# A change to a kernel

A Trainium2 kernel in raw Bass. Each change is traced through the code before it is run; then its result is given, and at the end why.

## The inputs

From the reference program:

~~~python
kernel_name = 'mk_prb_d1_jaxref_r8_b3a478'
_drawn_inputs = setup_inputs
def setup_inputs(seed: int=0):
    np.random.seed(seed)
    _w = jnp.asarray
    def _L0_attn_setup():
        import jax, jax.numpy as jnp
        import numpy as np
        B, N, D_MODEL, H, D_HEAD = (1, 256, 128, 16, 64)
        A0, A1, LIM = (1.0, 1.0, 1.0)
        def _fastmax_causal_p1(q, k, v):
            qn = jnp.max(jnp.linalg.norm(q, axis=-1), axis=-1)[..., None, None]
            kn = jnp.max(jnp.linalg.norm(k, axis=-1), axis=-1)[..., None, None]
            q = LIM * q / qn
            k = LIM * k / kn
            n = q.shape[2]
            kv = jnp.cumsum(k[..., :, None] * v[..., None, :], axis=2)
            num = A0 * jnp.cumsum(v, axis=2) + A1 * jnp.einsum('bhnd,bhnde->bhne', q, kv)
            ksum = jnp.cumsum(k, axis=2)
            den = A0 * jnp.arange(1, n + 1, dtype=q.dtype) + A1 * jnp.einsum('bhnd,bhnd->bhn', q, ksum)
            return num / den[..., None]
        key = jax.random.key(seed)
        ks = jax.random.split(key, 6)
        s = 1.0 / np.sqrt(D_MODEL).astype(np.float32)
        return {'X': jax.random.normal(ks[0], (B, N, D_MODEL), jnp.float32), 'Wq': jax.random.normal(ks[1], (H * D_HEAD, D_MODEL), jnp.float32) * s, 'Wk': jax.random.normal(ks[2], (H * D_HEAD, D_MODEL), jnp.float32) * s, 'Wv': jax.random.normal(ks[3], (H * D_HEAD, D_MODEL), jnp.float32) * s, 'Wo': jax.random.normal(ks[4], (D_MODEL, H * D_HEAD), jnp.float32) * s, 'bo': jnp.zeros((D_MODEL,), jnp.float32)}
    _L0_attn_in = _L0_attn_setup()
    def _L0_ffn_setup():
        import jax, jax.numpy as jnp
        import numpy as np
        NUM_EXPERTS = 8
        TOP_K = 2
        B, T, D, F = (4, 256, 128, 352)
        key = jax.random.key(seed)
        ks = jax.random.split(key, 5)
        return {'x': jax.random.normal(ks[0], (B, T, D), dtype=jnp.float32), 'router_w': jax.random.normal(ks[1], (D, NUM_EXPERTS), dtype=jnp.float32) * 0.02, 'gate_proj': jax.random.normal(ks[2], (NUM_EXPERTS, D, F), dtype=jnp.float32) * 0.02, 'up_proj': jax.random.normal(ks[3], (NUM_EXPERTS, D, F), dtype=jnp.float32) * 0.02, 'down_proj': jax.random.normal(ks[4], (NUM_EXPERTS, F, D), dtype=jnp.float32) * 0.02}
    _L0_ffn_in = _L0_ffn_setup()
    _d = {'L0_attn_X': _L0_attn_in['X'], 'L0_attn_Wq': _L0_attn_in['Wq'], 'L0_attn_Wk': _L0_attn_in['Wk'], 'L0_attn_Wv': _L0_attn_in['Wv'], 'L0_attn_Wo': _L0_attn_in['Wo'], 'L0_attn_bo': _L0_attn_in['bo'], 'L0_ffn_router_w': _L0_ffn_in['router_w'], 'L0_ffn_gate_proj': _L0_ffn_in['gate_proj'], 'L0_ffn_up_proj': _L0_ffn_in['up_proj'], 'L0_ffn_down_proj': _L0_ffn_in['down_proj']}
    _x0 = _d['L0_attn_X']
    _d['L0_attn_X'] = jax.random.normal(jax.random.fold_in(jax.random.key(seed), 1), (8, 1024, 128), dtype=_x0.dtype)
    del _x0
    return _d
def setup_inputs(seed=0):
    import zlib
    import numpy as np
    out = dict(_drawn_inputs(seed))
    spreads = {'L0_attn_bo': (0.0, 0.42)}
    factors = {'L0_ffn_router_w': 8.0,
     'L0_ffn_gate_proj': 8.0,
     'L0_ffn_up_proj': 8.0,
     'L0_ffn_down_proj': 8.0,
     'L0_attn_Wq': 8.0,
     'L0_attn_Wk': 8.0}
    for name, (base, spread) in spreads.items():
        noise = np.random.default_rng([zlib.crc32(name.encode()), seed]).standard_normal(out[name].shape)
        drawn = base * np.exp(spread * noise) if base else spread * noise
        out[name] = jnp.asarray(drawn.astype(out[name].dtype))
    for name, factor in factors.items():
        out[name] = (out[name] * factor).astype(out[name].dtype)
    return out
~~~

## The kernel

This version passes the check below. Parts that the changes do not touch are left out, as marked.

~~~python
import concourse.bass as bass
from concourse import mybir
from contextlib import ExitStack
B, N, D = 8, 1024, 128
H, DH = 16, 64
E, F = 8, 352
P = 128
C = B * N // P
CB = N // P
Q, HQ = 4, H // 4
U = 8
VE = D + 1
K2 = 2
TILES = K2 * C + E
SLOTS = (TILES + 2) * P
ROW = D + 4
DST, WGT = D, D + 1
SPARE = 2 * E + 1
RT = 8
OB = 4
FT = 3
AHEAD = 8
EPS = 1e-5
def build(nc, x, wq, wk, wv, wo, bo, rw, gate, up, down, out):
    f32, f32r, bf16 = mybir.dt.float32, mybir.dt.float32r, mybir.dt.bfloat16
    i32, u32 = mybir.dt.int32, mybir.dt.uint32
    ALU, ACT, AX = mybir.AluOpType, mybir.ActivationFunctionType, mybir.AxisListType
    xs_d = nc.dram_tensor("sorted_tokens", (SLOTS, ROW), f32, kind="Internal").ap()
    ys_d = nc.dram_tensor("expert_rows", (K2 * B * N + SPARE * P, D), f32, kind="Internal").ap()
    ctx = ExitStack()
    with ctx:
        at = [nc.sbuf_base]
        def place(name, shape, dt=f32, size=4):
            n = size
            for d in shape[1:]:
                n *= d
            t = nc.alloc_sbuf_tensor_at(name, shape, dt, offset=at[0])
            at[0] += -(-n // 32) * 32
            return t
        at[0] = -(-at[0] // 32) * 32
        xa = place("xa", [P, C + 3, D])
        rstd = place("rstd", [P, C + 3])
        nmr = place("nmr", [P, C + 3])
        nmr1 = place("nmr1", [P, C + 3])
        xn = place("xn", [P, 4, D])
        xTh, xTl = place("xTh", [P, 2, 2 * P], f32r), place("xTl", [P, 2, 2 * P], f32r)
        ident = place("ident", [P, P])
        causal = place("causal", [P, P])
        blank = place("blank", [P, SPARE, ROW])
        bob = place("bob", [P, D])
        Mf = place("Mf", [P, H, D])
        Mt = place("Mt", [P, 2, D])
        Wx = place("Wx", [P, H, VE])
        cc = place("cc", [P, B + 1, H])
        slot = place("slot", [P, C, K2], i32)
        meta = place("meta", [P, C, K2, 2])
        pad = place("pad", [P, E], i32)
        dump = place("dump", [P, 1], i32)
        tile_e = place("tile_e", [P, TILES + 3], i32)
        iot = place("iot", [P, TILES])
        endt = place("endt", [P, E])
        tef = place("tef", [P, TILES])
        sidx = place("sidx", [P, 2, K2], i32)
        pay = place("pay", [P, 2, K2, ROW])
        shared = at[0]
        WNh, WNl = place("WNh", [P, 2 * H * DH], f32r), place("WNl", [P, 2 * H * DH], f32r)
        rwf = place("rwf", [P, E])
        mv = place("mv", [P, C, 2])
        wmean = place("wmean", [P, 3, 8])
        t64 = place("t64", [P, 2, C])
        before = place("before", [P, P], bf16, 2)
        ones = place("ones", [P, P], bf16, 2)
        onesf = place("onesf", [P, P])
        Mt0 = place("Mt0", [P, 2, 2, D])
        WoT = place("WoT", [P, 8, D])
        xTf = place("xTf", [P, 2, P])
        wqn, wkn, wvn, won = (place(n, [P, 8, D]) for n in ("wqn", "wkn", "wvn", "won"))
        sq = place("sq", [P, 4, 512])
        ssq = place("ssq", [P, C, 2 * H])
        mx = place("mx", [P, B, 2 * H])
        mxa = place("mxa", [P, B, 2 * H])
        ra, rb = place("ra", [P, B, 2 * H]), place("rb", [P, B, 2 * H])
        L = place("L", [P, C, E])
        L2 = place("L2", [P, C, E])
        eqw = place("eqw", [P, C, E])
        oh = place("oh", [P, K2, C, E])
        ohb = place("ohb", [P, K2, C, E], bf16, 2)
        pre = place("pre", [P, K2 * C + 1, E])
# ... lines 89 to 95 left out
        iop = place("iop", [P, 1])
        padf = place("padf", [P, E])
        end1 = at[0]
        at[0] = shared
        Mh, Ml = zip(*((place(f"Mh{n}", [P, H, D], f32r), place(f"Ml{n}", [P, H, D], f32r)) for n in range(2)))
        uh, ul = place("uh", [P, U, 2, 2 * P], f32r), place("ul", [P, U, 2, 2 * P], f32r)
        Am = place("Am", [P, 2, HQ, P])
        Ah, Al = place("Ah", [P, Q, HQ, P], f32r), place("Al", [P, Q, HQ, P], f32r)
        xh, xl = place("xh", [P, 4, D], f32r), place("xl", [P, 4, D], f32r)
        zf = place("zf", [P, 2, HQ, P])
        Gf = place("Gf", [P, D])
        Gh, Gl = place("Gh", [P, 2, D], f32r), place("Gl", [P, 2, D], f32r)
        rden = place("rden", [P, Q, 2, 2])
        acc = place("acc", [P, 2, HQ, D])
        ysum = place("ysum", [P, 2, D])
        end2 = at[0]
        at[0] = shared
        guh, gul = place("guh", [P, E, 2, F], f32r), place("gul", [P, E, 2, F], f32r)
        xt = place("xt", [P, RT, ROW])
        xtTh, xtTl = place("xtTh", [P, 2, P], f32r), place("xtTl", [P, 2, P], f32r)
        wd = place("wd", [P, RT, 2])
        wdi = place("wdi", [P, RT], i32)
        sl = place("sl", [P, 2, F])
        act_ = place("act_", [P, 2, FT * P])
        aT = place("aT", [P, 2, FT, P])
        yt = place("yt", [P, RT, D])
        end3 = at[0]
        at[0] = shared
        er = place("er", [P, OB, K2, CB, D])
        ot = place("ot", [P, OB, CB, D])
        end4 = at[0]
        top = nc.sbuf_usable_end // 32 * 32 - 4 * E * (2 * F + FT * D)
        at[0] = top
        gu = place("gu", [P, E, 2, F])
        dn = place("dn", [P, E, FT, D])
        assert max(end1, end2, end3, end4) <= top and at[0] <= nc.sbuf_usable_end, (end1, end2, end3, end4, top)
        bank = [ctx.enter_context(nc.psum_tensor(f"bank{n}", [P, 512], f32)) for n in range(4)]
        ybank = [ctx.enter_context(nc.psum_tensor(f"ybank{n}", [P, 2, 512], f32)) for n in range(2)]
        bank += [ybank[n][:, m] for n in range(2) for m in range(2)]
        sems = {}
        def sem(name):
            sems[name] = ctx.enter_context(nc.semaphore(name))
            return sems[name]
        phase = sem("phase")
        s_pass = sem("s_pass")
        x_in, w_in, bo_in = [sem(f"x_in{n}") for n in range(8)], [sem(f"w_in{n}") for n in range(5)], sem("bo_in")
        s_ctr = sem("s_ctr")
        s_const, s_pool = sem("s_const"), sem("s_pool")
        s_tr, s_trh, s_trl = sem("s_tr"), sem("s_trh"), sem("s_trl")
        s_late, s_lateh, s_bs = sem("s_late"), sem("s_lateh"), sem("s_bs")
        s_stat, s_chain, s_rt, s_sqrt = sem("s_stat"), sem("s_chain"), sem("s_rt"), sem("s_sqrt")
        n_xn, n_xT, n_xTh, n_xTl = sem("n_xn"), sem("n_xT"), sem("n_xTh"), sem("n_xTl")
        n_qk, n_sq, n_red, n_lg, n_lc = sem("n_qk"), sem("n_sq"), sem("n_red"), sem("n_lg"), sem("n_lc")
        s_mx, s_all = sem("s_mx"), sem("s_all")
        r_oh, r_cnt = sem("r_oh"), sem("r_cnt")
        z_tail, z_out, c_xn, c_idx = sem("z_tail"), sem("z_out"), sem("c_xn"), sem("c_idx")
        c_out = [sem("c_out0"), sem("c_out1")]
        a_u, a_s, a_z, a_Y, a_G, a_xT = (sem(f"a_{n}") for n in ("u", "s", "z", "Y", "G", "xT"))
        e_uh, e_ul, e_Am, e_Ah, e_Al, e_z, e_r, e_Y, e_sum, e_y, e_G, e_Gs, e_xn, e_xh, e_xl, e_xTh, e_xTl, e_M = (
            sem(f"e_{n}") for n in ("uh", "ul", "Am", "Ah", "Al", "z", "r", "Y", "sum", "y", "G", "Gs",
                                    "xn", "xh", "xl", "xTh", "xTl", "M"))
        s_cc, s_pad = sem("s_cc"), sem("s_pad")
        s_Mt, s_Mh, s_gh, s_new, s_dummy = sem("s_Mt"), sem("s_Mh"), sem("s_gh"), sem("s_new"), sem("s_dummy")
        f_w, f_wh, f_wl = sem("f_w"), sem("f_wh"), sem("f_wl")
        f_dn, f_dz = sem("f_dn"), sem("f_dz")
        f_xt, f_sc = [sem(f"f_xt{n}") for n in range(RT)], [sem(f"f_sc{n}") for n in range(RT)]
        f_xT, f_xTh, f_xTl, f_wd, f_wi, f_g, f_u, f_sl, f_act, f_aT, f_aTc, f_y, f_yt = (
            sem(f"f_{n}") for n in
            ("xT", "xTh", "xTl", "wd", "wi", "g", "u", "sl", "act", "aT", "aTc", "y", "yt"))
        o_in, o_out = [sem(f"o_in{n}") for n in range(OB)], [sem(f"o_out{n}") for n in range(OB)]
        o_a, o_b = sem("o_a"), sem("o_b")
        f_ms = sem("f_ms")
        def ev(n, c, k=0):
            return n * (c + AHEAD) + k + 1
        def start_ahead(eng, *pairs, spare=0):
            for s, n in pairs:
                eng.sem_inc(s, n * AHEAD - spare)
        def barrier(eng, n):
            eng.drain().then_inc(phase, 1)
            eng.wait_ge(phase, 5 * n)
        JOBS = [("u", 0, 0), ("u", 0, 1), ("z", -1, 2), ("u", 0, 2), ("u", 0, 3), ("s", 0, 0),
                ("u", 0, 4), ("z", -1, 3), ("u", 0, 5), ("s", 0, 1),
                ("u", 0, 6), ("z", 0, 0), ("u", 0, 7), ("s", 0, 2), ("G", 0, 0),
                ("z", 0, 1), ("s", 0, 3), ("s", 1, 0), ("z", 0, 2),
                ("s", 1, 1), ("z", 0, 3), ("x", 2, 0), ("s", 1, 2), ("z", 1, 0), ("x", 3, 0), ("G", 1, 0),
                ("s", 1, 3), ("z", 1, 1)]
        FREED = {"u": (e_ul, U), "s": (e_Am, 4), "z": (e_z, 4), "G": (e_G, 1), "x": (e_xTl, 1)}
        def wide(kind, r, k=0):
            return bank[JOBS.index((kind, r, k)) % 4]
        def wait_wide(eng, p, kind, r, k=0):
            j = JOBS.index((kind, r, k)) - 4
            kind4, r4, k4 = JOBS[j]
            s, n = FREED[kind4]
            p4 = p if j >= 0 else p - 1
            eng.wait_ge(s, ev(n, p4 if kind4 == "u" else 2 * p4 + r4, k4))
        SETUP = [(t, n) for t in "qk" for n in range(2)]
        LATE = [("M", n) for n in range(4)] + [("o", n) for n in range(2)] + [("W", n) for n in range(4)]
        def heads_of(n):
            h0 = 8 * (n // 2) + n % 2
            return slice(h0, h0 + 7, 2)
        block = ctx.enter_context(nc.Block())
        @block.sync
        def _(sp):
# ... lines 199 to 205 left out
            sp.dma_start(rwf[:], rw).then_inc(w_in[4], 16)
            sp.dma_start(bob[:], bo.rearrange("(a d) -> a d", a=1).broadcast_to([P, D])).then_inc(bo_in, 16)
            sp.dma_start(gu[:, :, 0, :], gate.rearrange("e d f -> d e f")).then_inc(f_w, 16)
            sp.dma_start(gu[:, :, 1, :], up.rearrange("e d f -> d e f")).then_inc(f_w, 16)
            sp.wait_ge(f_dz, 1)
            for e in range(E):
                sp.dma_start(dn[:, e, 0:2, :], down[e, 0:256, :].rearrange("(t p) d -> p t d", p=P)).then_inc(f_dn, 16)
                sp.dma_start(dn[0:F - 256, e, 2, :], down[e, 256:F, :]).then_inc(f_dn, 16)
            sp.wait_ge(s_const, 7)
            sp.dma_start(xs_d[(K2 * C + 1) * P:SLOTS, :].rearrange("(t p) d -> p t d", p=P),
# ... lines 216 to 220 left out
            def load_tile(i, r):
                sp.dma_start(xt[:, r, :], xs_d[bass.ds((i + 1) * P, P), :]).then_inc(f_xt[r], 16)
            load_tile(0, 0)
            with sp.Fori(0, TILES // RT) as i4:
                for r in range(RT):
                    i = i4 * RT + r
# ... lines 227 to 240 left out
        def _(pool):
# ... lines 242 to 257 left out
            pool.affine_select(out=ident[:], in_=ident[:], compare_op=ALU.not_equal, fill=1.0,
                               base=0, pattern=[[-1, P]], channel_multiplier=1).then_inc(s_const, 1)
            pool.affine_select(out=causal[:], in_=causal[:], compare_op=ALU.is_ge, fill=0.0,
                               base=0, pattern=[[1, P]], channel_multiplier=-1).then_inc(s_const, 1)
            pool.affine_select(out=before[:], in_=before[:], compare_op=ALU.is_gt, fill=0.0,
                               base=0, pattern=[[1, P]], channel_multiplier=-1).then_inc(s_const, 1)
            pool.iota(ord8[:], pattern=[[-1, E]], base=E, channel_multiplier=0,
                      allow_small_or_imprecise_dtypes=True).then_inc(s_const, 1)
            pool.iota(iot[:], pattern=[[1, TILES]], base=0, channel_multiplier=0,
                      allow_small_or_imprecise_dtypes=True).then_inc(s_const, 1)
            pool.iota(iop[:], pattern=[[0, 1]], base=0, channel_multiplier=1,
# ... lines 269 to 275 left out
            for n in range(2):
                for r in range(RT):
                    pool.indirect_dma_start(ys_d, bass.IndirectOffsetOnAxis(ap=dump[:], axis=0),
                                            blank[:, 0, 0:D], None).then_inc(f_sc[r], 16)
                    pool.wait_ge(f_sc[r], 16 * (n + 1))
            pool.wait_ge(s_mx, 1)
            pool.partition_all_reduce(mxa[:].rearrange("p b h -> p (b h)"), mx[:].rearrange("p b h -> p (b h)"),
                                      P, bass.bass_isa.ReduceOp.max).then_inc(s_all, 1)
            def scale_M(b, bp, g):
                hs = bass.ds(2 * g, 2)
                pool.tensor_tensor(Mt[:], Mf[:, hs, :],
                                   cc[:, bass.ds(b, 1), hs].rearrange("p a h -> p (a h)").unsqueeze(2).broadcast_to([P, 2, D]),
                                   ALU.mult).then_inc(s_Mt, 1)
                pool.wait_ge(s_Mt, U * b + g + 1)
                pool.wait_ge(a_u, ev(U, 4 * b - 5, g))
                pool.sem_inc(s_pass, 1)
                pool.tensor_copy(Mh[bp][:, hs, :], Mt[:]).then_inc(s_Mh, 1)
                pool.wait_ge(s_Mh, U * b + g + 1)
                pool.tensor_tensor(Ml[bp][:, hs, :], Mt[:], Mh[bp][:, hs, :], ALU.subtract).then_inc(e_M, 1)
                pool.wait_ge(e_M, ev(U, b, g))
            def scatter(c, s):
                pool.wait_ge(c_xn, c + 1)
                pool.sem_inc(s_pass, 1)
                pool.tensor_copy(sidx[:, s, :], slot[:, bass.ds(c, 1), :].rearrange("p a k -> p (a k)")).then_inc(c_idx, 1)
                pool.tensor_copy(pay[:, s, :, D:D + 2], meta[:, bass.ds(c, 1)].rearrange("p a k m -> p (a k) m")).then_inc(c_idx, 1)
                pool.wait_ge(c_idx, 2 * c + 2)
                pool.sem_inc(s_pass, 1)
                for k in range(K2):
                    pool.indirect_dma_start(
                        xs_d, bass.IndirectOffsetOnAxis(ap=sidx[:, s, k:k + 1], axis=0),
                        pay[:, s, k, :], None).then_inc(c_out[s], 16)
            def scores_lo(c, q):
                pool.wait_ge(e_Ah, ev(4, c, q))
                pool.tensor_tensor(Al[:, q], Am[:, q % 2], Ah[:, q], ALU.subtract).then_inc(e_Al, 1)
            def x_lo(c, r):
                pool.wait_ge(e_xh, ev(1, c))
                pool.tensor_tensor(xl[:, r % 4], xn[:, r % 4], xh[:, r % 4], ALU.subtract).then_inc(e_xl, 1)
            def y_add(c, s):
                pool.wait_ge(e_y, ev(1, c - 1))
                pool.wait_ge(e_Y, ev(4, c, 3))
                pool.tensor_tensor(ysum[:], acc[:, s, 0:2], acc[:, s, 2:4], ALU.add).then_inc(e_sum, 1)
                pool.wait_ge(e_sum, AHEAD + c + 2)
                pool.tensor_tensor(xa[:, bass.ds(c + 1, 1), :].rearrange("p a d -> p (a d)"),
                                   ysum[:, 0], ysum[:, 1], ALU.add).then_inc(e_y, 1)
            def attend_pair(p, pr, b, bp, half):
                A = 2 * p
# ... lines 322 to 338 left out
            for g in range(U + 1):
                if g < U:
                    if g >= 2:
                        pool.wait_ge(e_M, ev(U, 0, g - 2))
                    pool.tensor_tensor(Mt0[:, g % 2], Mf[:, 2 * g:2 * g + 2, :],
                                       cc[:, 0, 2 * g:2 * g + 2].unsqueeze(2).broadcast_to([P, 2, D]),
                                       ALU.mult).then_inc(s_Mt, 1)
                if g > 0:
                    hs = slice(2 * g - 2, 2 * g)
                    pool.wait_ge(s_Mh, g)
                    pool.tensor_tensor(Ml[0][:, hs, :], Mt0[:, (g - 1) % 2], Mh[0][:, hs, :], ALU.subtract).then_inc(e_M, 1)
            pool.drain().then_inc(phase, 1)
            pool.wait_ge(s_pad, 1)
            pool.wait_ge(z_tail, 16)
            for e in range(E):
                pool.indirect_dma_start(xs_d, bass.IndirectOffsetOnAxis(ap=pad[:, e:e + 1], axis=0),
                                        blank[:, e, :], None).then_inc(z_out, 16)
            pool.wait_ge(phase, 5)
            for t, v in ((Al[:, 2:4].bitcast(f32), 0.0), (ul[:, 4:8, :, P:2 * P].bitcast(f32), 0.0), (zf[:, 1], 1.0)):
                pool.memset(t, v).then_inc(s_dummy, 1)
            x_lo(0, 0)
            x_lo(1, 1)
            pool.wait_ge(z_out, 16 * E)
            with pool.Fori(0, B // 2) as b2:
                for bp in range(2):
                    b = b2 * 2 + bp
                    with pool.Fori(0, CB // 4) as half:
                        for pr in range(2):
                            attend_pair(b * (CB // 2) + half * 2 + pr, pr, b, bp, half)
            y_add(C - 1, 1)
            for s in range(2):
                pool.wait_ge(c_out[s], 16 * K2 * (C // 2))
            barrier(pool, 2)
            pool.memset(act_[:], 0.0).then_inc(f_ms, 1)
            pool.memset(wd[:], 0.0).then_inc(f_ms, 1)
            pool.memset(aT[:], 0.0).then_inc(f_ms, 1)
            for e in range(E - 2, E):
                pool.wait_ge(f_wh, e - (E - 2) + 1)
                pool.tensor_tensor(gul[:, e], gu[:, e], guh[:, e], ALU.subtract).then_inc(f_wl, 1)
            with pool.Fori(0, TILES // RT) as i4:
                for r in range(RT):
                    i = i4 * RT + r
                    pool.wait_ge(f_sc[r], 16 * (i4 + 2))
                    pool.wait_ge(f_wd, ev(1, i))
                    pool.sem_inc(s_pass, 1)
                    pool.tensor_copy(wdi[:, r:r + 1], wd[:, r, 0:1]).then_inc(f_wi, 1)
                    pool.wait_ge(f_wi, ev(1, i))
                    pool.wait_ge(f_yt, ev(1, i))
                    pool.sem_inc(s_pass, 1)
                    pool.indirect_dma_start(ys_d, bass.IndirectOffsetOnAxis(ap=wdi[:, r:r + 1], axis=0),
                                            yt[:, r, :], None).then_inc(f_sc[r], 16)
            for r in range(RT):
                pool.wait_ge(f_sc[r], 16 * (TILES // RT + 2))
            barrier(pool, 3)
            with pool.Fori(0, B // OB) as b4:
                for s in range(OB):
                    pool.wait_ge(o_in[s], 16 * K2 * (b4 + 1))
                    pool.tensor_tensor(er[:, s, 0], er[:, s, 0], er[:, s, 1], ALU.add).then_inc(o_a, 1)
        @block.scalar
        def _(act):
            start_ahead(act, (n_xn, 1), (n_xTh, 1), (n_sq, 4), (e_uh, U), (e_Ah, 4),
                        (e_xn, 1), (e_xh, 1), (e_xTh, 1), (f_xTh, 1), (f_sl, 1))
            start_ahead(act, (e_z, 4), (f_yt, 1), spare=2)
            place_of = {"q": 0, "k": 1024}
# ... lines 403 to 410 left out
            def normalised(dst, c, shift):
                return act.activation(dst, xa[:, bass.ds(c + 1, 1), :].rearrange("p a d -> p (a d)"), ACT.Identity,
                                      scale=rstd[:, bass.ds(c + 1, 1)], bias=shift[:, bass.ds(c + 1, 1)])
            def xn_norms(c, s):
                act.wait_ge(n_xT, ev(1, c - 2))
                normalised(xn[:, s, 0:D], c, nmr).then_inc(n_xn, 1)
            def xT_norms(c, s):
                act.wait_ge(n_xT, ev(1, c))
                act.wait_ge(n_lg, ev(1, c - 2))
                act.activation(xTh[:, s, 0:P], bank[4 + s][:, 0:P], ACT.Copy)
                act.activation(xTf[:, s, :], bank[4 + s][:, 0:P], ACT.Copy).then_inc(n_xTh, 1)
# ... lines 422 to 434 left out
            def late_out(j):
                kind, n = LATE[j]
                act.wait_ge(s_late, j + 1)
                if kind == "o":
                    dst = WoT[:, 4 * n:4 * n + 4, :]
                else:
                    dst = Mf[:, heads_of(n), :] if kind == "M" else Wx[:, heads_of(n), 0:D]
                act.activation(dst, bank[j % 4][:].rearrange("p (h d) -> p h d", d=D), ACT.Copy).then_inc(s_lateh, 1)
# ... lines 443 to 454 left out
            def for_scatter(c, s, p):
                act.wait_ge(c_out[s], 16 * K2 * p)
                normalised(pay[:, s, 0, 0:D], c, nmr)
                normalised(pay[:, s, 1, 0:D], c, nmr).then_inc(c_xn, 1)
            def normalise(c, r):
                act.wait_ge(a_G, ev(1, c - 4))
                act.wait_ge(e_xl, ev(1, c - 4))
                normalised(xn[:, r % 4], c, nmr1).then_inc(e_xn, 1)
            def x_hi(c, r):
                act.wait_ge(e_xn, ev(1, c))
                act.wait_ge(a_z, ev(4, c - 4, 3))
                act.activation(xh[:, r % 4], xn[:, r % 4], ACT.Copy).then_inc(e_xh, 1)
            def transposed(c, r):
                act.wait_ge(a_xT, ev(1, c))
                act.activation(xTh[:, r // 2 % 2, P * (r % 2):P * (r % 2) + P], wide("x", 2 + r % 2)[:, 0:P],
                               ACT.Copy).then_inc(e_xTh, 1)
            def u_hi(p, g):
                act.wait_ge(a_u, ev(U, p, g))
                act.wait_ge(a_z, ev(4, 2 * p - 1, g // 2))
                act.activation(uh[:, g].rearrange("p h i -> p (h i)"), wide("u", 0, g)[:], ACT.Identity,
                               bias=1.0 / D).then_inc(e_uh, 1)
            def scores_hi(c, q):
                act.wait_ge(e_Am, ev(4, c, q))
                act.wait_ge(a_z, ev(4, c - 1, q))
                act.activation(Ah[:, q], Am[:, q % 2], ACT.Copy).then_inc(e_Ah, 1)
            def z_out_(c, r, q):
                act.wait_ge(a_z, ev(4, c, q))
                act.wait_ge(a_Y, ev(4, c, q - 2) if q >= 2 else ev(4, c - 1, q + 2))
                act.activation(zf[:, q % 2], wide("z", r, q)[:].rearrange("p (h i) -> p h i", i=P), ACT.Copy).then_inc(e_z, 1)
            def attend_pair(p, pr):
                A, Z = 2 * p, 2 * p - 1
# ... lines 486 to 508 left out
                z_out_(A, 0, 3)
                transposed(A + 2, 2 * pr + 2)
                scores_hi(A + 1, 2)
                z_out_(A + 1, 1, 0)
                transposed(A + 3, 2 * pr + 3)
                for_scatter(A + 2, 0, p + 1)
                scores_hi(A + 1, 3)
                z_out_(A + 1, 1, 1)
                for_scatter(A + 3, 1, p + 1)
            for c in range(2):
                normalise(c, c)
            for c in range(2):
                transposed(c, c)
            for c in range(2):
                x_hi(c, c)
            for s in range(2):
                normalised(pay[:, s, 0, 0:D], s, nmr)
                normalised(pay[:, s, 1, 0:D], s, nmr).then_inc(c_xn, 1)
            with act.Fori(0, C // 4) as c4:
                for pr in range(2):
                    attend_pair(c4 * 2 + pr, pr)
            z_out_(C - 1, -1, 2)
            z_out_(C - 1, -1, 3)
            act.preload_act_table(ACT.Silu)
            barrier(act, 2)
            act.wait_ge(f_w, 32)
            for e in (E - 2, E - 1, *range(E - 2)):
                act.activation(guh[:, e], gu[:, e], ACT.Copy).then_inc(f_wh, 1)
            def tile_hi(i, s):
                act.wait_ge(f_xT, ev(1, i))
                act.wait_ge(f_u, ev(1, i - 2))
                act.activation(xtTh[:, s, :], bank[0][:, 0:P], ACT.Copy).then_inc(f_xTh, 1)
            def result(i, r, s, uses):
                act.wait_ge(f_y, ev(1, i))
                act.wait_ge(f_sc[r], 16 * uses)
                act.activation(yt[:, r, :], bank[6 + s][:, 0:D], ACT.Copy, scale=wd[:, r, 1:2]).then_inc(f_yt, 1)
            tile_hi(0, 0)
            with act.Fori(0, TILES // RT) as i4:
                for r in range(RT):
                    i, s = i4 * RT + r, r % 2
                    tile_hi(i + 1, 1 - s)
                    act.wait_ge(f_g, ev(1, i))
                    act.wait_ge(f_act, ev(1, i - 2))
                    act.activation(sl[:, s, :], bank[1 + s][:, 0:F], ACT.Silu).then_inc(f_sl, 1)
                    result(i - 2, (r - 2) % RT, s, i4 + 2 if r >= 2 else i4 + 1)
            result(TILES - 2, RT - 2, 0, TILES // RT + 1)
            result(TILES - 1, RT - 1, 1, TILES // RT + 1)
            barrier(act, 3)
            with act.Fori(0, B // OB) as b4:
                for s in range(OB):
                    b = b4 * OB + s
                    act.wait_ge(o_b, ev(1, b))
                    act.dma_start(out[bass.ds(b * CB, CB)].rearrange("c p d -> p c d"), ot[:, s]).then_inc(o_out[s], 16)
        @block.vector
        def _(dve):
# ... lines 564 to 568 left out
            def link(ins):
                links[0] += 1
                ins.then_inc(s_chain, 1)
                dve.wait_ge(s_chain, links[0])
            def rsqrt(dst, val, root, tmp):
                link(dve.reciprocal(dst, root))
                link(dve.tensor_tensor(tmp, dst, dst, ALU.mult))
                link(dve.tensor_tensor(tmp, tmp, val, ALU.mult))
                link(dve.tensor_scalar(tmp, tmp, -0.5, 1.5, ALU.mult, ALU.add))
                link(dve.tensor_tensor(dst, dst, tmp, ALU.mult))
            def centre(n, t):
                dve.wait_ge(w_in[n], 16)
                link(dve.tensor_reduce(wmean[:, n, :], t[:], AX.X, ALU.add))
                link(dve.tensor_scalar(wmean[:, n, :], wmean[:, n, :], 1.0 / D, None, ALU.mult))
                dve.tensor_tensor(t[:], t[:], wmean[:, n, :].unsqueeze(2).broadcast_to([P, 8, D]),
                                  ALU.subtract).then_inc(s_ctr, 1)
            centre(0, wqn)
            centre(1, wkn)
            def weights_lo(j):
                kind, n = SETUP[j]
                o = (1024 if kind == "k" else 0) + 512 * n
                dve.wait_ge(s_trh, j + 1)
                dve.tensor_tensor(WNl[:, o:o + 512], bank[j][:], WNh[:, o:o + 512], ALU.subtract).then_inc(s_trl, 1)
# ... lines 592 to 603 left out
            dve.wait_ge(s_chain, links[0])
            dve.tensor_scalar(t64[:, 0, :], mv[:, :, 1], EPS, None, ALU.add).then_inc(s_stat, 1)
            dve.wait_ge(s_sqrt, 1)
            rsqrt(rstd[:, 1:C + 1], t64[:, 0, :], t64[:, 1, :], mm[:])
            dve.scalar_tensor_tensor(nmr[:, 1:C + 1], mv[:, :, 0], -1.0, rstd[:, 1:C + 1], ALU.mult, ALU.mult).then_inc(s_stat, 1)
            dve.wait_ge(s_stat, 2)
            dve.tensor_scalar(nmr1[:, 1:C + 1], nmr[:, 1:C + 1], 1.0, None, ALU.add).then_inc(s_stat, 1)
            def xTl_norms(c, s):
                dve.wait_ge(n_xTh, ev(1, c))
                dve.tensor_tensor(xTl[:, s, 0:P], bank[4 + s][:, 0:P], xTh[:, s, 0:P], ALU.subtract).then_inc(n_xTl, 1)
            xTl_norms(0, 0)
            centre(2, wvn)
            with dve.Fori(0, C // 2) as c2:
                for s in range(2):
                    c = c2 * 2 + s
                    for j in range(4):
                        dve.wait_ge(n_sq, ev(4, c, j))
                        dve.tensor_reduce(ssq[:, bass.ds(c, 1), 8 * j:8 * j + 8].rearrange("p a h -> p (a h)"),
                                          sq[:, j, :].rearrange("p (h e) -> p h e", e=DH),
                                          AX.X, ALU.add).then_inc(n_red, 1)
                        if j == 0:
                            xTl_norms(c + 1, 1 - s)
# ... lines 626 to 628 left out
            dve.wait_ge(n_lc, ev(1, C - 1))
            dve.tensor_reduce(mx[:], ssq[:].rearrange("p (b c) h -> p b h c", b=B), AX.X, ALU.max).then_inc(s_mx, 1)
            bc = [P, C, E]
            link(dve.tensor_reduce(m1[:], L[:], AX.X, ALU.max))
            def first_of(best, src, k):
                link(dve.tensor_tensor(eqw[:], src[:], best[:].unsqueeze(2).broadcast_to(bc), ALU.is_equal))
                link(dve.tensor_tensor(eqw[:], eqw[:], ord8[:].unsqueeze(1).broadcast_to(bc), ALU.mult))
                link(dve.tensor_reduce(slf[:, 0:C], eqw[:], AX.X, ALU.max))
                link(dve.tensor_tensor(oh[:, k], ord8[:].unsqueeze(1).broadcast_to(bc),
                                       slf[:, 0:C].unsqueeze(2).broadcast_to(bc), ALU.is_equal))
                dve.tensor_copy(ohb[:, k], oh[:, k]).then_inc(r_oh, 1)
            dve.wait_ge(s_const, 9)
# ... lines 641 to 645 left out
            link(dve.scalar_tensor_tensor(L2[:].rearrange("p c e -> p (c e)"),
                                          oh[:, 0].rearrange("p c e -> p (c e)"), -3.0e38,
                                          L[:].rearrange("p c e -> p (c e)"), ALU.mult, ALU.add))
            link(dve.tensor_reduce(m2[:], L2[:], AX.X, ALU.max))
            first_of(m2, L2, 1)
            dve.tensor_tensor(mm[:], m2[:], m1[:], ALU.subtract).then_inc(s_rt, 1)
            link(dve.memset(pre[:, 0, :], 0.0))
            dve.wait_ge(r_cnt, 1)
            for k in range(K2):
                for e in range(E):
                    first = 0.0 if k == 0 else pre[:, C, e:e + 1]
                    links[0] += 1
                    dve.tensor_tensor_scan(pre[:, k * C + 1:(k + 1) * C + 1, e], onesf[:, 0:C],
                                                bank[2 + k][:].rearrange("p (c e) -> p c e", e=E)[:, :, e],
                                                first, ALU.mult, ALU.add).then_inc(s_chain, 1)
                dve.wait_ge(s_chain, links[0])
            link(dve.tensor_copy(cnt[:], pre[:, K2 * C, :]))
            link(dve.tensor_scalar(til[:], cnt[:], float(P - 1), None, ALU.add))
            link(dve.tensor_copy(cnti[:], til[:]))
            link(dve.tensor_single_scalar(cnti[:], cnti[:], 7, ALU.logical_shift_right))
            link(dve.tensor_copy(til[:], cnti[:]))
            link(dve.tensor_tensor_scan(endt[:], onesf[:, 0:E], til[:], 0.0, ALU.mult, ALU.add))
            link(dve.tensor_tensor(base[:], endt[:], til[:], ALU.subtract))
            link(dve.tensor_scalar(base[:], base[:], float(P), float(P), ALU.mult, ALU.add))
            link(dve.tensor_scalar(padf[:], endt[:], float(P), iop[:, 0:1], ALU.mult, ALU.add))
            link(dve.tensor_copy(pad[:], padf[:]))
            dve.sem_inc(s_pad, 1)
            for k in range(K2):
                kc = slice(k * C, (k + 1) * C)
                link(dve.tensor_tensor(posn[:, kc], pre[:, kc], bank[k][:].rearrange("p (c e) -> p c e", e=E), ALU.add))
            link(dve.tensor_tensor(posn[:], posn[:], base[:].unsqueeze(1).broadcast_to([P, K2 * C, E]), ALU.add))
            link(dve.tensor_tensor(posn[:], posn[:], oh[:].rearrange("p k c e -> p (k c) e"), ALU.mult))
            link(dve.tensor_reduce(slf[:], posn[:], AX.X, ALU.add))
            link(dve.tensor_copy(slot[:].rearrange("p c k -> p k c"), slf[:].rearrange("p (k c) -> p k c", k=K2)))
            dve.wait_ge(s_sqrt, 3)
            link(dve.tensor_scalar(m1[:], mm[:], 1.0, None, ALU.add))
            link(dve.reciprocal(wtop[:, 0, :], m1[:]))
            link(dve.tensor_tensor(wtop[:, 1, :], wtop[:, 0, :], mm[:], ALU.mult))
            link(dve.tensor_copy(meta[:, :, :, 1], wtop[:].rearrange("p k c -> p c k")))
            barrier(dve, 1)
            def transposed_lo(c, r):
                t = slice(P * (r % 2), P * (r % 2) + P)
                dve.wait_ge(e_xTh, ev(1, c))
                dve.tensor_tensor(xTl[:, r // 2 % 2, t], wide("x", 2 + r % 2)[:, 0:P],
                                  xTh[:, r // 2 % 2, t], ALU.subtract).then_inc(e_xTl, 1)
            def u_lo(p, g):
                dve.wait_ge(e_uh, ev(U, p, g))
                dve.scalar_tensor_tensor(ul[:, g].rearrange("p h i -> p (h i)"), wide("u", 0, g)[:], 1.0 / D,
                                         uh[:, g].rearrange("p h i -> p (h i)"), ALU.add, ALU.subtract).then_inc(e_ul, 1)
            def mask(c, s, q):
                dve.wait_ge(a_s, ev(4, c, q))
                dve.wait_ge(e_Al, ev(4, c, q - 2) if q >= 2 else ev(4, c - 1, q + 2))
                dve.tensor_tensor(Am[:, q % 2], wide("s", s, q)[:].rearrange("p (h i) -> p h i", i=P),
                                  causal[:].unsqueeze(1).broadcast_to([P, HQ, P]), ALU.mult).then_inc(e_Am, 1)
            def ys(q):
                return ybank[q % 2][:, :, 0:2 * VE].rearrange("p b (h e) -> p b h e", e=VE)
            def inverse(c, q):
                dve.wait_ge(a_Y, ev(4, c, q))
                dve.reciprocal(rden[:, q], ys(q)[:, :, :, D]).then_inc(e_r, 1)
            def weigh(c, s, q):
                dve.wait_ge(e_r, ev(4, c, q))
                if q == 0:
                    dve.wait_ge(e_sum, ev(1, c - 2))
                else:
                    dve.wait_ge(e_Y, ev(4, c, q - 1))
                for i in range(HQ):
                    y_, d_ = ys(q)[:, i // 2, i % 2, 0:D], rden[:, q, i // 2, i % 2:i % 2 + 1]
                    if q == 0 and i > 1:
                        last = dve.tensor_scalar(acc[:, s, i], y_, d_, None, ALU.mult)
                    else:
                        before_ = acc[:, s, i]
                        if q == 0:
                            before_ = bob[:] if i == 1 else xa[:, bass.ds(c + 1, 1), :].rearrange("p a d -> p (a d)")
                        last = dve.scalar_tensor_tensor(acc[:, s, i], y_, d_, before_, ALU.mult, ALU.add)
                last.then_inc(e_Y, 1)
            def G_add(c, s):
                dve.wait_ge(a_G, ev(1, c))
                dve.tensor_tensor(Gf[:], wide("G", s)[:, 0:D], Gf[:], ALU.add).then_inc(e_G, 1)
            def G_split(c, s):
                dve.wait_ge(e_G, ev(1, c))
                dve.wait_ge(a_z, ev(4, c - 1, 3))
                dve.tensor_copy(Gh[:, 1 - s], Gf[:]).then_inc(s_gh, 1)
                dve.wait_ge(s_gh, c + 1)
                dve.tensor_tensor(Gl[:, 1 - s], Gf[:], Gh[:, 1 - s], ALU.subtract).then_inc(e_Gs, 1)
# ... lines 730 to 738 left out
            with dve.Fori(0, B) as b:
                with dve.Fori(0, CB // 4) as half:
                    for pr in range(2):
                        p = b * (CB // 2) + half * 2 + pr
                        A, Z = 2 * p, 2 * p - 1
# ... lines 744 to 758 left out
                        mask(A, 0, 2)
                        weigh(Z, 1, 3)
                        G_add(A, 0)
                        inverse(A, 0)
                        mask(A, 0, 3)
                        weigh(A, 0, 0)
                        G_split(A, 0)
                        mask(A + 1, 1, 0)
                        inverse(A, 1)
                        mask(A + 1, 1, 1)
                        weigh(A, 0, 1)
                        inverse(A, 2)
                        transposed_lo(A + 2, 2 * pr + 2)
                        mask(A + 1, 1, 2)
                        weigh(A, 0, 2)
                        inverse(A, 3)
                        G_add(A + 1, 1)
                        weigh(A, 0, 3)
                        transposed_lo(A + 3, 2 * pr + 3)
                        mask(A + 1, 1, 3)
                        G_split(A + 1, 1)
                        inverse(A + 1, 0)
                        weigh(A + 1, 1, 0)
                dve.wait_ge(e_Gs, ev(1, b * CB + CB))
                dve.memset(Gf[:], 0.0).then_inc(s_new, 1)
                dve.wait_ge(s_new, b + 1)
            link(dve.memset(tile_e[:], 0))
            link(dve.tensor_scalar(tef[:], iot[:], endt[:, 0:1], None, ALU.is_ge))
            for e in range(1, E):
                link(dve.scalar_tensor_tensor(tef[:], iot[:], endt[:, e:e + 1], tef[:], ALU.is_ge, ALU.add))
            link(dve.tensor_scalar(tef[:], tef[:], float(E - 1), None, ALU.min))
            link(dve.tensor_copy(tile_e[:, 2:TILES + 2], tef[:]))
            for q in range(1, Q):
                inverse(C - 1, q)
                weigh(C - 1, 1, q)
            barrier(dve, 2)
            for e in range(E - 2):
                dve.wait_ge(f_wh, e + 3)
                dve.tensor_tensor(gul[:, e], gu[:, e], guh[:, e], ALU.subtract).then_inc(f_wl, 1)
            def tile_lo(i, s):
                dve.wait_ge(f_xTh, ev(1, i))
                dve.tensor_tensor(xtTl[:, s, :], bank[0][:, 0:P], xtTh[:, s, :], ALU.subtract).then_inc(f_xTl, 1)
            def tile_meta(i, r):
                dve.wait_ge(f_wi, ev(1, i - RT))
                dve.wait_ge(f_yt, ev(1, i - RT))
                dve.tensor_copy(wd[:, r, :], xt[:, r, D:D + 2]).then_inc(f_wd, 1)
            def hidden_out(i, s):
                dve.wait_ge(f_aT, ev(1, i))
                dve.wait_ge(f_y, ev(1, i - 2))
                dve.tensor_copy(aT[:, s].rearrange("p t i -> p (t i)"), bank[5][:, 0:FT * P]).then_inc(f_aTc, 1)
            dve.wait_ge(f_ms, 3)
            tile_lo(0, 0)
            tile_meta(0, 0)
            with dve.Fori(0, TILES // RT) as i4:
                for r in range(RT):
                    i, s = i4 * RT + r, r % 2
                    tile_lo(i + 1, 1 - s)
                    tile_meta(i + 1, (r + 1) % RT)
                    hidden_out(i - 1, 1 - s)
                    dve.wait_ge(f_sl, ev(1, i))
                    dve.wait_ge(f_u, ev(1, i))
                    dve.wait_ge(f_aT, ev(1, i - 2))
                    dve.tensor_tensor(act_[:, s, 0:F], bank[3 + s][:, 0:F], sl[:, s, :], ALU.mult).then_inc(f_act, 1)
            hidden_out(TILES - 1, 1)
            barrier(dve, 3)
            with dve.Fori(0, B // OB) as b4:
                for s in range(OB):
                    b = b4 * OB + s
                    dve.wait_ge(o_out[s], 16 * (b4 + 1))
                    dve.wait_ge(o_a, ev(1, b))
                    dve.tensor_tensor(ot[:, s], er[:, s, 0], xa[:, bass.ds(b * CB + 1, CB), :], ALU.add).then_inc(o_b, 1)
        @block.tensor
        def _(pe):
# ... lines 832 to 836 left out
            def split3(dst, ah, al, bh, bl, start=True, stop=True):
                pe.matmul(dst, ah, bh, start=start, stop=False)
                pe.matmul(dst, al, bh, start=False, stop=False)
                return pe.matmul(dst, ah, bl, start=False, stop=stop)
# ... lines 841 to 843 left out
            def transpose4(dst, kind, n):
                for i in range(4):
                    last = pe.transpose(dst[:, P * i:P * i + P], natural[kind][:, 4 * n + i, :], ident[:])
                return last
# ... lines 848 to 852 left out
            def xT_for_norms(c, s):
                pe.wait_ge(n_xn, ev(1, c))
                pe.wait_ge(n_xTl, ev(1, c - 2))
                pe.transpose(bank[4 + s][:, 0:P], xn[:, s, 0:D], ident[:]).then_inc(n_xT, 1)
# ... lines 857 to 894 left out
            barrier(pe, 1)
            def transpose_x(c, r, p=None):
                if p is not None:
                    wait_wide(pe, p, "x", 2 + r % 2)
                pe.wait_ge(e_xn, ev(1, c))
                pe.transpose(wide("x", 2 + r % 2)[:, 0:P], xn[:, r % 4], ident[:]).then_inc(a_xT, 1)
            def u(p, pr, b, bp, g):
                wait_wide(pe, p, "u", 0, g)
                pe.wait_ge(e_M, ev(U, b, g))
                for n in range(2):
                    last = split3(wide("u", 0, g)[:, 2 * P * n:2 * P * n + 2 * P],
                                  Mh[bp][:, 2 * g + n, :], Ml[bp][:, 2 * g + n, :], xTh[:, pr, :], xTl[:, pr, :])
                last.then_inc(a_u, 1)
            def scores(p, pr, s, q):
                wait_wide(pe, p, "s", s, q)
                pe.wait_ge(e_ul, ev(U, p, 2 * q + 1))
                t = slice(P * s, P * s + P)
                split3(wide("s", s, q)[:].rearrange("p (h i) -> p h i", i=P), xTh[:, pr, t], xTl[:, pr, t],
                       uh[:, 2 * q:2 * q + 2, :, t].rearrange("p g h i -> p (g h) i"),
                       ul[:, 2 * q:2 * q + 2, :, t].rearrange("p g h i -> p (g h) i")).then_inc(a_s, 1)
# ... lines 915 to 933 left out
            def Y(c, q):
                pe.wait_ge(e_Y, ev(4, c, q - 2) if q >= 2 else ev(4, c - 1, q + 2))
                pe.wait_ge(e_z, ev(4, c, q))
                for i in range(HQ):
                    last = pe.matmul(ybank[q % 2][:, i // 2, VE * (i % 2):VE * (i % 2) + VE], zf[:, q % 2, i, :],
                                     Wx[:, HQ * q + i, :], start=True, stop=True)
                last.then_inc(a_Y, 1)
            def G(p, pr, s):
                wait_wide(pe, p, "G", s)
                x_ = xn[:, 2 * pr + s]
                pe.matmul(wide("G", s)[:, 0:D], x_, x_, start=True, stop=True).then_inc(a_G, 1)
# ... lines 945 to 970 left out
                Y(A, 1)
                scores(p, pr, 1, 1)
                z(p, 0, 2 * pr, 3, first)
                transpose_x(A + 2, 2 * pr + 2, p)
                Y(A, 2)
                scores(p, pr, 1, 2)
                z(p, 1, 2 * pr + 1, 0)
                transpose_x(A + 3, 2 * pr + 3, p)
                G(p, pr, 1)
                Y(A, 3)
                scores(p, pr, 1, 3)
                z(p, 1, 2 * pr + 1, 1)
                Y(A + 1, 0)
            transpose_x(0, 0)
            transpose_x(1, 1)
            with pe.Fori(0, B // 2) as b2:
                for bp in range(2):
                    b = b2 * 2 + bp
                    for n in range(CB // 2):
                        attend_pair(b * (CB // 2) + n, n % 2, b, bp, n == 0)
            z(C // 2, -1, 3, 2)
            Y(C - 1, 1)
            z(C // 2, -1, 3, 3, last=True)
            Y(C - 1, 2)
            Y(C - 1, 3)
            barrier(pe, 2)
            pe.wait_ge(f_ms, 3)
            pe.wait_ge(f_wl, E)
            pe.wait_ge(f_dn, 32 * E)
            expert_reg = [pe.alloc_register(f"expert{n}") for n in range(4)]
            def load_expert(i, r):
                pe.reg_load(expert_reg[r % 4], tile_e[0:1, bass.ds(i + 2, 1)])
            def tile_expert(r):
                return pe.snap(expert_reg[r % 4], min_val=0, max_val=E - 1)
            def transpose_tile(i, r):
                pe.wait_ge(f_xTl, ev(1, i - 1))
                pe.transpose(bank[0][:, 0:P], xt[:, r, 0:D], ident[:]).then_inc(f_xT, 1)
            def gate_up(i, s, ex, g, free, done):
                pe.wait_ge(free, ev(1, i - 2))
                wh = guh[:, bass.ds(ex, 1), g, :].rearrange("p a f -> p (a f)")
                wl = gul[:, bass.ds(ex, 1), g, :].rearrange("p a f -> p (a f)")
                split3(bank[1 + 2 * g + s][:, 0:F], xtTh[:, s, :], xtTl[:, s, :], wh, wl).then_inc(done, 1)
            def transpose_hidden(i, s):
                pe.wait_ge(f_act, ev(1, i))
                pe.wait_ge(f_aTc, ev(1, i - 1))
                for t in range(FT):
                    last = pe.transpose(bank[5][:, P * t:P * t + P], act_[:, s, P * t:P * t + P], ident[:])
                last.then_inc(f_aT, 1)
            def down_(i, s, ex):
                pe.wait_ge(f_aTc, ev(1, i))
                pe.wait_ge(f_yt, ev(1, i - 2))
                for t in range(FT):
                    last = pe.matmul(bank[6 + s][:, 0:D], aT[:, s, t, :], dn[:, bass.ds(ex, 1), t, :].rearrange("p a f -> p (a f)"),
                                     start=(t == 0), stop=(t == FT - 1))
                last.then_inc(f_y, 1)
            pe.wait_ge(f_xt[0], 16)
            transpose_tile(0, 0)
            for n in (-2, -1, 0):
                load_expert(n, n)
            with pe.Fori(0, TILES // RT) as i4:
                ex2, ex1 = tile_expert(-2), tile_expert(-1)
                for r in range(RT):
                    i, s = i4 * RT + r, r % 2
                    ex = tile_expert(r)
                    pe.wait_ge(f_xTl, ev(1, i))
                    gate_up(i, s, ex, 0, f_sl, f_g)
                    pe.wait_ge(f_xt[(r + 1) % RT], 16 * (i4 + 1) if r < RT - 1 else 16 * (i4 + 2))
                    transpose_tile(i + 1, (r + 1) % RT)
                    transpose_hidden(i - 1, 1 - s)
                    gate_up(i, s, ex, 1, f_act, f_u)
                    load_expert(i + 1, r + 1)
                    down_(i - 2, s, ex2)
                    ex2, ex1 = ex1, ex
            transpose_hidden(TILES - 1, 1)
            for n in (TILES - 2, TILES - 1):
                down_(n, n % 2, tile_expert(n))
            barrier(pe, 3)
_INS = ["L0_attn_X", "L0_attn_Wq", "L0_attn_Wk", "L0_attn_Wv", "L0_attn_Wo", "L0_attn_bo",
        "L0_ffn_router_w", "L0_ffn_gate_proj", "L0_ffn_up_proj", "L0_ffn_down_proj"]
def kernel(**inputs):
    import numpy as np
    import concourse.bacc as bacc
    from concourse import mybir as mb
    from concourse.bass_utils import run_bass_kernel_spmd as run
    nc = bacc.Bacc("TRN2", target_bir_lowering=False, num_devices=1)
    arrays, args = {}, []
    for name in _INS:
        a = np.ascontiguousarray(inputs[name])
        arrays[f"in_{name}"] = a
        args.append(nc.dram_tensor(f"in_{name}", a.shape, mb.dt.from_np(a.dtype), kind="ExternalInput").ap())
    args.append(nc.dram_tensor("out_0", (C, P, D), mb.dt.float32, kind="ExternalOutput").ap())
# ... lines 1062 to 1065 left out
~~~

## The check

Each version is built for the chip and then run in the instruction-level simulator with its race detector on. The run must end, and the outputs must be finite and agree with the reference within bounds. A version can fail by a data race, a semaphore race, a deadlock, NaN or inf, wrong values, a read of memory that it has not written, or a refusal by the build. The simulator fills memory that was never written with NaN and refuses most reads of bytes that still belong to an earlier tile.

## Change 1, to the kernel above

~~~diff
--- before.py
+++ after.py
@@ -59,7 +59,6 @@
         tile_e = place("tile_e", [P, TILES + 3], i32)
         iot = place("iot", [P, TILES])
         endt = place("endt", [P, E])
-        tef = place("tef", [P, TILES])
         sidx = place("sidx", [P, 2, K2], i32)
         pay = place("pay", [P, 2, K2, ROW])
         shared = at[0]
@@ -119,6 +118,8 @@
         act_ = place("act_", [P, 2, FT * P])
         aT = place("aT", [P, 2, FT, P])
         yt = place("yt", [P, RT, D])
+        ge = place("ge", [P, TILES, E])
+        tef = place("tef", [P, TILES])
         end3 = at[0]
         at[0] = shared
         er = place("er", [P, OB, K2, CB, D])
@@ -164,7 +165,7 @@
             ("xT", "xTh", "xTl", "wd", "wi", "g", "u", "sl", "act", "aT", "aTc", "y", "yt"))
         o_in, o_out = [sem(f"o_in{n}") for n in range(OB)], [sem(f"o_out{n}") for n in range(OB)]
         o_a, o_b = sem("o_a"), sem("o_b")
-        f_ms = sem("f_ms")
+        f_ms, f_te = sem("f_ms"), sem("f_te")
         def ev(n, c, k=0):
             return n * (c + AHEAD) + k + 1
         def start_ahead(eng, *pairs, spare=0):
@@ -372,8 +373,8 @@
             pool.memset(act_[:], 0.0).then_inc(f_ms, 1)
             pool.memset(wd[:], 0.0).then_inc(f_ms, 1)
             pool.memset(aT[:], 0.0).then_inc(f_ms, 1)
-            for e in range(E - 2, E):
-                pool.wait_ge(f_wh, e - (E - 2) + 1)
+            for e in range(E - 3, E):
+                pool.wait_ge(f_wh, e - (E - 3) + 1)
                 pool.tensor_tensor(gul[:, e], gu[:, e], guh[:, e], ALU.subtract).then_inc(f_wl, 1)
             with pool.Fori(0, TILES // RT) as i4:
                 for r in range(RT):
@@ -532,7 +533,7 @@
             act.preload_act_table(ACT.Silu)
             barrier(act, 2)
             act.wait_ge(f_w, 32)
-            for e in (E - 2, E - 1, *range(E - 2)):
+            for e in (*range(E - 3, E), *range(E - 3)):
                 act.activation(guh[:, e], gu[:, e], ACT.Copy).then_inc(f_wh, 1)
             def tile_hi(i, s):
                 act.wait_ge(f_xT, ev(1, i))
@@ -782,18 +783,18 @@
                 dve.wait_ge(e_Gs, ev(1, b * CB + CB))
                 dve.memset(Gf[:], 0.0).then_inc(s_new, 1)
                 dve.wait_ge(s_new, b + 1)
-            link(dve.memset(tile_e[:], 0))
-            link(dve.tensor_scalar(tef[:], iot[:], endt[:, 0:1], None, ALU.is_ge))
-            for e in range(1, E):
-                link(dve.scalar_tensor_tensor(tef[:], iot[:], endt[:, e:e + 1], tef[:], ALU.is_ge, ALU.add))
-            link(dve.tensor_scalar(tef[:], tef[:], float(E - 1), None, ALU.min))
-            link(dve.tensor_copy(tile_e[:, 2:TILES + 2], tef[:]))
             for q in range(1, Q):
                 inverse(C - 1, q)
                 weigh(C - 1, 1, q)
             barrier(dve, 2)
-            for e in range(E - 2):
-                dve.wait_ge(f_wh, e + 3)
+            link(dve.memset(tile_e[:], 0))
+            link(dve.tensor_tensor(ge[:], iot[:].unsqueeze(2).broadcast_to([P, TILES, E]),
+                                   endt[:].unsqueeze(1).broadcast_to([P, TILES, E]), ALU.is_ge))
+            link(dve.tensor_reduce(tef[:], ge[:], AX.X, ALU.add))
+            link(dve.tensor_scalar(tef[:], tef[:], float(E - 1), None, ALU.min))
+            dve.tensor_copy(tile_e[:, 2:TILES + 2], tef[:]).then_inc(f_te, 1)
+            for e in range(E - 3):
+                dve.wait_ge(f_wh, e + 4)
                 dve.tensor_tensor(gul[:, e], gu[:, e], guh[:, e], ALU.subtract).then_inc(f_wl, 1)
             def tile_lo(i, s):
                 dve.wait_ge(f_xTh, ev(1, i))
@@ -994,9 +995,6 @@
             Y(C - 1, 2)
             Y(C - 1, 3)
             barrier(pe, 2)
-            pe.wait_ge(f_ms, 3)
-            pe.wait_ge(f_wl, E)
-            pe.wait_ge(f_dn, 32 * E)
             expert_reg = [pe.alloc_register(f"expert{n}") for n in range(4)]
             def load_expert(i, r):
                 pe.reg_load(expert_reg[r % 4], tile_e[0:1, bass.ds(i + 2, 1)])
@@ -1025,8 +1023,12 @@
                 last.then_inc(f_y, 1)
             pe.wait_ge(f_xt[0], 16)
             transpose_tile(0, 0)
+            pe.wait_ge(f_ms, 3)
+            pe.wait_ge(f_te, 1)
             for n in (-2, -1, 0):
                 load_expert(n, n)
+            pe.wait_ge(f_wl, E)
+            pe.wait_ge(f_dn, 32 * E)
             with pe.Fori(0, TILES // RT) as i4:
                 ex2, ex1 = tile_expert(-2), tile_expert(-1)
                 for r in range(RT):
~~~

### Trace

1. Hunks, in order.
 - `tef` leaves the persistent area, so `shared` drops by 136·4 = 544 bytes.
 - `ge` [P,136,8] and `tef` [P,136] are placed after `yt` in the third overlay.
 - Semaphore `f_te` is added.
 - Pool's low-half split covers experts 5, 6, 7 with waits 1, 2, 3 on `f_wh`.
 - ACT's `guh` order becomes 5, 6, 7, 0..4.
 - DVE's tile-to-expert table moves from before `barrier(dve, 2)` to after it. The nine compare steps become one `tensor_tensor` plus one `tensor_reduce`, and the last copy increments `f_te`. DVE's split covers experts 0..4 with waits 4..8.
 - PE drops its waits on `f_ms`, `f_wl`, `f_dn` right after `barrier(pe, 2)`. They return after `transpose_tile(0, 0)`, with a new `f_te` wait before `load_expert`.

2. Space. C = 64 and TILES = 136.
 - Third overlay before: `guh`+`gul` 45056, `xt` 4224, `xtTh`+`xtTl` 2048, `wd` 64, `wdi` 32, `sl` 2816, `act_` 3072, `aT` 3072, `yt` 4096, which is 64480.
 - With `ge` 4352 and `tef` 544 it is 69376.
 - Second overlay: `Mh`/`Ml` 32768, `uh`/`ul` 32768, `Am` 4096, `Ah`/`Al` 16384, `xh`/`xl` 4096, `zf` 4096, `Gf` 512, `Gh`/`Gl` 2048, `rden` 64, `acc` 4096, `ysum` 1024, which is 101952.
 
 `end3` stays below `end2`, and `end2` itself falls by 544. The space assert over `max(end1, end2, end3, end4)` cannot newly fire.

3. Aliasing of `ge` and `tef`. They cover bytes 64480 to 69376 from `shared`. In the attention phase those bytes are the tail of `ul` (49152..65536) and the head of `Am` (65536..69632). Does an attention reader of `ul` or `Am` overlap DVE's write of `ge`? PE reads `ul`, ACT and Pool read `Am`. Each drains in its own `barrier(…, 2)`, and DVE writes `ge` only after `phase` reaches 10. The Trainium skill's PSUM page says a drain waits for the engine to go fully idle, so that increment is a completion signal. The old accesses are ordered.

4. Is anything else in those bytes after barrier 2? `yt` ends at 64480, where `ge` begins. The next overlay uses `er` 32768 plus `ot` 16384 = 49152 bytes, below `ge`, and comes after barrier 3. No other buffer shares them.

5. The shift of `shared`. All overlays move together. Before barrier 1 Pool writes `Ml[0]`, and `Mh[0]` is filled too, at offsets 0..16384. In the first overlay those are `WNh` and `WNl`, 8192 each. The relative overlap is the same, because `ge` and `tef` are added only after `yt`. `gu` and `dn` are set from the top and do not move.

6. Who writes `iot` and `endt`? `pool.iota(iot[:], ...)` and the DVE scan into `endt` both run before barrier 1, and both buffers remain above `shared` in the persistent list. Neither has a printed writer later. `tef` has no printed use in an earlier phase.

7. Legality of the compare. `iot[:].unsqueeze(2).broadcast_to([P, TILES, E])` has steps 1, 0, and `endt[:].unsqueeze(1)` has steps 0, 1. The output is dense [P,136,8] in fp32. All start at partition 0, so the different-quadrant case of the Trainium skill's VectorE page does not arise. Both inputs are in SBUF and the dtypes are 4 bytes. The reduce runs over the innermost dimension, the free one, in fp32.

8. Values. For tile t the old chain gave the sum over e of (t ≥ endt[e]), then min 7. The new form gives the eight flags in `ge[:, t, :]` and sums them. With t = 0 and endt[0] > 0 both are 0. For t past all ends both give 8, clamped to 7. Sums of ones are exact. Same table.

9. Same-engine hazards on DVE. The VectorE page warns that the pipeline flush does not make a read-after-write safe. `ge` to reduce, reduce to min, and min to copy are each preceded by a `link`, which waits on `s_chain` at `links[0]`. The `tile_e` memset is linked too, so the final copy over columns 2..137 comes after it. The final copy has no wait, but the next DVE instructions touch `gul`, `gu`, `guh` only. `links[0]` counts a straight-line sequence, none inside a `Fori`, so moving five links (memset, compare, reduce, min, and one fewer for the copy, thus four) keeps each wait equal to the increments issued.

10. PE's read of `tile_e`. It used to be ordered by barrier 2. Now `pe.wait_ge(f_te, 1)` stands before `load_expert(-2)`, which reads column 0; -1 reads column 1, 0 reads column 2. `f_te` is attached to the copy itself, and the memset that fills columns 0 and 1 completed before that copy was issued. In the loop `load_expert(i + 1)` reaches i + 1 = 136, column 138, which the memset wrote (width 139). Nothing rewrites `tile_e` later.

11. Split counts. ACT's increments: 1→5, 2→6, 3→7, 4→0, 5→1, 6→2, 7→3, 8→4. Pool: e = 5 waits 1, e = 6 waits 2, e = 7 waits 3. DVE: e = 0 waits 4, e = 2 waits 6, e = 4 waits 8. Each read of `guh[:, e]` follows its write. `f_wl` gets 3 + 5 = 8 = E, so the total wait by PE is met only when both engines have finished. Experts 0..7 are each written once.

12. PE's early `transpose_tile(0, 0)`. It waits `f_xt[0]` ≥ 16 and `f_xTl` ≥ ev(1, -1) = 8, the head start; the line that gives this (DVE's opening) is left out, and the call needs the same value as before. It reads `xt[:, 0, 0:D]` and `ident`, and writes `bank[0]`. None of `act_`, `wd`, `aT`, `gul`, `dn` is read. Old users of `bank[0]` ended before barrier 2. Is there another user in the meantime? ACT's `guh` copies and DVE's table are in SBUF only; `tile_hi(0, 0)` waits `f_xT` ≥ 9. Ordered.

13. The waits now behind it. `act_` and `aT` are first read by PE in `transpose_hidden(-1)` and `down_(-2)`, after `f_ms` 3. `gul` is first read in `gate_up(0)`, after `f_wl` 8; `guh` is covered by the same count, since each subtract follows its `f_wh`. `dn` follows `f_dn` 256. DVE keeps its own `f_ms` wait before `tile_meta`.

14. Cycle check. DVE's table needs only barrier 2 and `s_chain`. DVE's split needs ACT's copies, which need `f_w` 32. Pool's memsets and split need ACT only. PE needs these plus `f_xt[0]` and `f_dn`, from SP. ACT reaches `tile_hi` after its eight copies and needs PE's first transpose, which now depends on less. No cycle.

15. `f_te` has one increment and one wait. The printed list allots about 125 semaphores with it, under the 256 on the core, of which some are reserved.

16. Weighing. The riskiest new access is PE's `reg_load` of `tile_e`, which lost the barrier's cover; `pe.wait_ge(f_te, 1)` closes it. Next is DVE's write of `ge` over `ul`/`Am`, closed by `barrier(dve, 2)`. No fault stands; the remainder of doubt lies in left-out lines and builder behaviour. The forecast is that the version passes.

Verdict before the run: it passes the check (chance of passing: 93 in 100).

### Result

The version passed the check.

## Why change 1 passed

A near version failed with a semaphore race:

~~~text
SemaphoreRace: DVE (I-3403) waits for semaphore $223 f_ms >= 3, which can be met by Pool (I-1515) (incremented it to 1), Pool (I-1516) (incremented it to 2), Pool (I-1517) (incremented it to 3) and also by Pool (I-1515) (incremented it to 1), Pool (I-1516) (incremented it to 2), DVE (I-3391) (incremented it to 4): on hardware the wait may pass after either.
~~~

From that version to this one:

~~~diff
--- before.py
+++ after.py
@@ -166,5 +166,5 @@
         o_in, o_out = [sem(f"o_in{n}") for n in range(OB)], [sem(f"o_out{n}") for n in range(OB)]
         o_a, o_b = sem("o_a"), sem("o_b")
-        f_ms = sem("f_ms")
+        f_ms, f_te = sem("f_ms"), sem("f_te")
         def ev(n, c, k=0):
             return n * (c + AHEAD) + k + 1
@@ -793,5 +793,5 @@
             link(dve.tensor_reduce(tef[:], ge[:], AX.X, ALU.add))
             link(dve.tensor_scalar(tef[:], tef[:], float(E - 1), None, ALU.min))
-            dve.tensor_copy(tile_e[:, 2:TILES + 2], tef[:]).then_inc(f_ms, 1)
+            dve.tensor_copy(tile_e[:, 2:TILES + 2], tef[:]).then_inc(f_te, 1)
             for e in range(E - 3):
                 dve.wait_ge(f_wh, e + 4)
@@ -1024,5 +1024,6 @@
             pe.wait_ge(f_xt[0], 16)
             transpose_tile(0, 0)
-            pe.wait_ge(f_ms, 4)
+            pe.wait_ge(f_ms, 3)
+            pe.wait_ge(f_te, 1)
             for n in (-2, -1, 0):
                 load_expert(n, n)
~~~

The place that could most easily break is the signal for the rebuilt expert table. It is now written after `barrier(dve, 2)`, so the barrier no longer orders it before PE's `reg_load`. The copy carries `.then_inc(f_te, 1)` and PE waits `f_te >= 1` before `load_expert`. The four linked steps before the copy also order the memset of columns 0, 1 and 138.

The near version put that increment on `f_ms` and made PE wait for 4. PE was sound, since 4 needs all four increments. The message names DVE's own `dve.wait_ge(f_ms, 3)`, meant for Pool's three memsets of `act_`, `wd` and `aT`. DVE's copy comes earlier in its own stream, so two Pool increments plus its own also reach 3. The wait then no longer proves the third memset, `aT`, is done, and the later `hidden_out` copies into `aT` lose that guard.

The rule, from the message: a threshold wait must not be reachable with the help of an increment that it does not count and that is ordered neither after the wait nor after the increments it counts. With `f_te` separate, `f_ms` receives exactly three Pool increments, and both waits for 3, on PE and DVE, need all of them. `f_te` has one increment and one wait. The other moved waits, `f_wl >= E` and `f_dn >= 32 * E`, stand before the first `gate_up` and `down_`.

On a chip. No chip run of this version is shown, and a pass in the simulator leaves that open.

The trace in hindsight. The forecast was right. Steps 10, 13 and 15 decided it: `f_te` orders the table, DVE keeps its `f_ms` wait, and `f_te` has one increment and one wait. The trace never said why sharing `f_ms` would fail.

Step 1 is false in "nine compare steps": one `tensor_scalar` plus seven `scalar_tensor_tensor` make eight. Step 9 is false in "moving five links": eleven links were removed and four added.

Step 12 rested on DVE's left-out opening for the head start of `f_xTl`; the pass settles that in the simulator, as it does the doubts about builder behaviour. The sums 64480, 69376 and 101952, and the count of 125 semaphores, recount correctly.

To carry over. When a new producer's signal replaces a barrier, check every existing wait on the chosen semaphore, including waits on the producer's own engine, for thresholds that the new increment could help reach early. A wait for the full total at one consumer does not protect a smaller threshold at another.
